# A change to a kernel

A Trainium2 kernel in raw Bass. Each change is traced through the code before it is run; then its result is given, and at the end why.

## The inputs

The reference program's inputs, by name, type and shape:

~~~text
x: float32 [16, 256, 320]
ctx_2048: float32 [16, 256, 512]
fside_S_0: float32 [256]
L0_xattn_Wq: float32 [320, 320]
L0_xattn_Wk: float32 [512, 320]
L0_xattn_Wv: float32 [512, 320]
L0_xattn_Wk_ip: float32 [512, 320]
L0_xattn_Wv_ip: float32 [512, 320]
L0_xattn_Wout: float32 [320, 320]
L0_xattn_bout: float32 [320]
L1_xattn_W_q: float32 [320, 320]
L1_xattn_W_k: float32 [512, 320]
L1_xattn_W_v: float32 [512, 320]
L1_xattn_W_k_ip: float32 [512, 320]
L1_xattn_W_v_ip: float32 [512, 320]
L1_xattn_W_out: float32 [320, 320]
L1_xattn_b_out: float32 [320]
~~~

## The kernel

This version passes the check below. Parts that the changes do not touch are left out, as marked.

~~~python
from contextlib import ExitStack
import concourse.bass as bass
from concourse import mybir
F32 = mybir.dt.float32
F32R = mybir.dt.float32r
I32 = mybir.dt.int32
ALU = mybir.AluOpType
ACT = mybir.ActivationFunctionType
AX = mybir.AxisListType
B, S, C, CD, H, D = 16, 256, 320, 512, 20, 16
T = 256
HG = 4
NGRP = H // HG
SLOT = 32
CK, CC = 112, (0, 112, 208)
TWICE = 3 * CK - C
CO, TWICE_O = (0, 112, 209), 3 * CK - C - 1
MT = [(0, 112), (112, 112), (224, 96)]
OF_GROUP = ((0,), (0, 1), (1,), (1, 2), (2,))
KC = CD // 128
Q_PARTS = (0, 1, 0)
K_PARTS = (0, 0, 1)
KQ, KM = 65, 65
STACKS = 2 * len(Q_PARTS)
LEAD, ROWS = 11, 2
SCALE = float(D) ** -0.5
EPS = 1e-12
ROOT_STEPS, ROOT_SEED = 12, float(0x5f3759df)
NP = 8
S1, G1 = B * H, B * NGRP
T0, T1 = -2 * H, 2 * S1 + 4 * H
NT0, NI0, NV0, TRK0 = 77, T - 77, D + 1, KM + 4
NT, NI, NV, TRK1 = T - 4, 4, D + 6, KM + 2
N2 = NT - 128
NIP = B * NI
NS, NZ = 4, 6
AT0 = dict(q=(-9, -5, -1), k=(-8, -4, 0), spill=(-7, -3, 1), x_in=-22, xts=-14, c_in=-15, cts=-1, tl=2, norm=3, g0=3, tpt=4,
           sem=6, v=(10, 14, 18), xb_in=53, pv_out=HG + 2, sum_in=46, rec=48, rs_out=50, rows_in=(52, 54, 56), mul=(54, 56, 58), hi=(55, 57, 59), lo=(56, 58, 60), om=(64, 67), y=(65, 68), yt=(72, 73), out=69, out_t=74)
AT1 = dict(q=(0, 4, 9), k=(1, 5, 10), spill=(2, 6, 11), x_in=-22, xts=-9, c_in=-15, ctn=-4, cts=-2, v=(6, 8), gr=(12, 13), gl=(13, 14),
           kbd=9, scm=17, vip_in=38, vip=46, cmb=48, rs=((48, 49, 50, 51, 52, 53), (48, 49, 50, 51, 52, 53)), inv=56, f0=60, f2=61, sub=64, tx=65, sum=68, f1=71,
           ptt=72, hst=(74, 76), htl=(75, 77), om=(78, 82), y=(79, 83), out=84, xb_in=66)
NORM, ONCE = -9, -6
ROOTS = tuple(range(2 * H, 2 * H + 32, 4))
FILL0, WV0, WO0 = 4 - H, (-7 - H, -3 - H), -8
WQ_IN, WQ_HI, WQ_LO = S1 - 39, S1 - 35, S1 - 34
WK_IN, WK_HI, WK_LO = S1 - 38, S1 - 33, S1 - 32
WV_IN, WV_HI, WV_LO = S1 - 28, S1 - 24, S1 - 23
WO_IN, WO_HI, WO_LO = S1 + 28, S1 + 32, S1 + 33
MASKS_IN, SMALL, PADS, SEL_IN = S1 - 21, S1 - 19, S1 - 30, S1 - 16
ONES_OF = (S1 - 18, S1 + 2)
def of0(t, off):
    b, r = divmod(t - off, H)
    return b + 1 if r == 0 and 0 <= b + 1 < B else None
def of1(t, off):
    return of0(t - S1, off)
def both(t, off0, off1):
    return [b for b in (of0(t, off0), None if of1(t, off1) is None else B + of1(t, off1)) if b is not None]
def due_group(t, off, lo=0, hi=2 * G1):
    g, r = divmod(t - off, HG)
    return g if r == 0 and lo <= g < hi else None
def stacked(b):
    return 16 * STACKS * b + (16 if b > B else 0)
def mrows(g):
    return 16 * (g // 2 + 1)
class Ring:
    def __init__(self, banks):
        self.banks, self.freed, self.until, self.bank = banks, [None] * len(banks), [T0] * len(banks), {}
    def take(self, key, freed, until, among):
        n = min(range(among), key=lambda i: self.until[i])
        free, self.freed[n], self.until[n] = self.freed[n], freed, until
        self.bank[key] = self.banks[n]
        return self.bank[key], free
def product(e, out, pairs):
    for n, (lhs, rhs) in enumerate(pairs):
        ins = e.matmul(out, lhs, rhs, start=(n == 0), stop=(n == len(pairs) - 1))
    return ins
def product3(e, out, lhs, rhs, cut_l, cut_r, chunks):
    return product(e, out, [(cut_l(lhs[i], c), cut_r(rhs[j], c)) for c in range(chunks) for i, j in ((0, 0), (1, 0), (0, 1))])
def semaphores(nc, ctx, names):
    return {n: ctx.enter_context(nc.semaphore("s_" + n)) for n in names.split()}
def whole(w_dr):
    return w_dr.rearrange("(k p) n -> p k n", p=128)
def build(nc, ctx, a, parts_h, sel_h, rows_h, vall, pv_h, sums_h, x1, x1_t, out):
    def tiles(stack):
        def sb(name, shape, dt=F32):
            return stack.enter_context(nc.sbuf_tensor(name, shape, dt))
        def pair(name, shape):
            return sb(name + "H", shape, F32R), sb(name + "L", shape, F32R)
        return sb, pair
    with ExitStack() as raw:
        sb, _ = tiles(raw)
        WQR, WKR, WVR, WOR = ([sb(f"{n}R{i}", [128, k, C]) for i in range(2)] for n, k in (("WQ", 3), ("WK", KC), ("WV", KC), ("WO", 3)))
    sb, pair = tiles(ctx)
    WQ, WK, WV, WO = pair("WQ", [128, 3, C]), pair("WK", [128, KC, C]), pair("WV", [128, KC, C]), pair("WO", [128, 3, C])
    IDENT, MASK, HALF = sb("IDENT", [128, 128]), sb("MASK", [128, 2]), sb("HALF", [128, 8])
    XT, XTS = sb("XT", [128, 3, S]), pair("XTS", [128, 3, S])
    CT, CTS = sb("CT", [128, KC, T]), pair("CTS", [128, KC, T])
    QKF, PARTS = sb("QKF", [128, 3, 2 * S]), sb("PARTS", [128, 3, 2, 2 * S], F32R)
    QS, KS = sb("QS", [TRK0, H, S], F32R), sb("KS", [TRK0, H, T], F32R)
    MX, MN, NH = sb("MX", [128, 2, 2, 2 * HG]), sb("MN", [128, 2, 2, 4 * HG], F32R), sb("NH", [128, 2, 8 * HG])
    P, PVS = sb("P", [128, NP, 2 * S]), sb("PVS", [128, 2 * S])
    HS, HT, XB = sb("HS", [128, 2, C + 1]), pair("HT", [128, 3, S]), sb("XB", [128, 2, C])
    VB = sb("VB", [128, 2, 2, H, SLOT])
    KIP, RN = sb("KIP", [128, 3, NIP]), sb("RN", [128, 2, NIP])
    ZS = [sb(f"ZS{k}", [128, S]) for k in range(3)]
    with ExitStack() as first:
        sb, pair = tiles(first)
        with ExitStack() as raw:
            WVIR = [raw.enter_context(nc.sbuf_tensor(f"WVIR{i}", [128, KC, C], F32)) for i in range(2)]
        WVI = pair("WVI", [128, KC, C])
        VA, TA, ST = sb("VA", [NT0, 2, H, SLOT]), sb("TA", [128, 2, 2 * S]), sb("ST", [128, 2, 2 * S])
        SN, TMP = sb("SN", [128, 2, 2, NI0]), sb("TMP", [128, 2, 2, NI0])
        G0, TP, TPT, TPM = sb("G0", [NT0, T]), sb("TP", [128, 2, NT0]), sb("TPT", [NT0, S]), sb("TPM", [128, 4, 2])
        sb("in_on1", [128, 1392])
        SUMS, MASKR = sb("SUMS", [80, 2, 128]), sb("MASKR", [80, 128])
        OT, RB = sb("OT", [CK, 2, 2 * S]), sb("RB", [CK, 2, 2 * S])
        YT, IPONE = sb("YT", [128, 3, S]), sb("IPONE", [128, H])
    with ExitStack() as second:
        sb, pair = tiles(second)
        PH, KMASK, KBD = sb("PH", [128, NS, 2 * S], F32R), sb("KMASK", [128, 8, 4]), sb("KBD", [128, 3, 8, 4])
        VMASK, E21 = sb("VMASK", [80, C]), sb("E21", [128, SLOT])
        sb("in_wvi", [128, 32])
        SC, RZ = sb("SC", [128, 3, 2, 80]), sb("RZ", [128, 2, H])
        sb("in_va", [128, 118])
        VIP = sb("VIP", [80, 2, C + 1])
        PM, ZP = sb("PM", [128, 2, 2 * S]), sb("ZP", [128, 2, 2 * S])
        GH, GL = sb("GH", [128, 2, 3, 128], F32R), sb("GL", [128, 2, 3, 128], F32R)
# ... lines 128 to 130 left out
        PT, FM = sb("PT", [80, S]), sb("FM", [128, 3, 2, H])
    ZS += [PVS[:, S:2 * S]]
    def bank(name):
        return ctx.enter_context(nc.psum_tensor(name, [128, 512], F32))
    NAT = [bank(f"NAT{k}") for k in range(2)]
    TR = [bank(f"TR{k}") for k in range(2)]
    PV = bank("PV")
    ring = Ring([bank(f"MISC{k}") for k in range(2)] + [bank("GP")])
    GP = ring.banks[2]
    def take(key, freed, t, slots=None):
        return ring.take(key, freed, t + (slots or (1.3 if t < S1 else 0.8)), 3 if t < S1 - 2 else 2)
    flat = P[:, :, :].rearrange("p r n -> p (r n)")
    ki_raw, vi_raw = (flat[:, n:n + KC * C].rearrange("p (k n) -> p k n", n=C) for n in (0, KC * C))
    CIP, SQ = (flat[:, n:n + KC * NIP].rearrange("p (k n) -> p k n", n=NIP) for n in (2 * KC * C, 2 * KC * C + KC * NIP))
    ONES, VALL = flat[:, 3072:3200], flat[0:NIP, 3200:3200 + C]
# ... lines 146 to 151 left out
    FILLS, PV_OUTS = 8, HG * 16
    block = ctx.enter_context(nc.Block())
    def of_v(b):
        return 3 * min(b, B) + 2 * max(b - B, 0)
    def of_ht(b, i):
        return 3 * b + 3 if b < B else 3 * B + 2 * (b - B) + i + 1
    def heads_of(b):
        return ON1[:, b % 2, :, :].rearrange("p a (h s) -> p a h s", s=NV)
    def tr_free(e, s):
        if s >= 2:
            e.wait_ge(q["sum"] if s - 2 < S1 else q["exp"], s - 1)
    def root_step(e, b, n):
        z, y, w = NRM[:, 0, :, :], NRM[:, 1, :, :], NRM[:, 2, :, :]
        if n == 0:
            if b == 0:
                e.wait_ge(q["ht_lo"], 3 * B)
                e.wait_ge(q["pv"], G1)
            e.wait_ge(q["on"], NGRP * (b + 1))
            e.tensor_scalar(z, heads_of(b)[:, :, :, D + 5], 1e-30, None, ALU.max).then_inc(q["nrm"], 1)
            return
# ... lines 172 to 182 left out
    def parts_low(e, b, m):
        mn, w = MT[m][1], S + T if b < B else S + NT
        e.tensor_tensor(PARTS[0:mn, m, 1, 0:w], QKF[0:mn, m, 0:w], PARTS[0:mn, m, 0, 0:w].bitcast(F32), ALU.subtract).then_inc(q["qk_lo"], 1)
    @block.tensor
    def _(e):
        for t in range(T0, T1):
            g = due_group(t, HG + 5, G1)
            if g is not None:
                k, free = take(("on", g), (q["on"], g - G1 + 1), t, 0.5)
                e.wait_ge(*free)
                e.wait_ge(q["pvs"], g + 1)
                for i in range(2):
                    ins = e.transpose(k[:, i * 128:(i + 1) * 128], PVS[:, i * 128:(i + 1) * 128], IDENT[:, :])
                ins.then_inc(q["ont"], 1)
            b = of0(t, AT0["sem"])
# ... lines 198 to 314 left out
            for i, off in enumerate(AT1["hst"]):
                b = of1(t, off)
                if b is not None:
                    k, free = take(("hst", B + b, i), (q["ht_lo"], of_ht(B + b, i)), t, 1.4)
                    e.wait_ge(*free)
                    if i == 0:
                        e.wait_ge(q["tx"], b + 1)
                        e.wait_ge(q["pt"], b + 1)
                        e.wait_ge(q["vip"], b + 1)
                    for c, c0 in enumerate(CO):
                        e.matmul(k[0:CK, c * 128:(c + 1) * 128], HS[:, i, c0:c0 + CK], IDENT[:, :], start=True, stop=False, is_transpose=True)
                        ins = e.matmul(k[0:CK, c * 128:(c + 1) * 128], VIP[:, b % 2, c0:c0 + CK], PT[:, i * 128:(i + 1) * 128], start=False, stop=True)
                    ins.then_inc(q["hst"], 1)
            for i in range(2):
                for b in both(t, AT0["om"][i], AT1["om"][i]):
# ... lines 330 to 333 left out
                    if i == 0 and b == B:
                        e.wait_ge(q["w1_lo"], 4)
                    e.wait_ge(q["ht_lo"], of_ht(b, i))
                    product3(e, k[:, 0:C], HT, WO, lambda x, c: x[0:CK, c, i * 128:(i + 1) * 128],
                             lambda w, c: w[0:CK, c, :], 3).then_inc(q["om"], 1)
            for i, off in enumerate(AT0["yt"]):
                b = of0(t, off)
                if b is not None:
# ... lines 342 to 344 left out
                    for c, c0 in enumerate(CC):
                        ins = e.transpose(k[0:CK, c * 128:(c + 1) * 128], XB[:, i, c0:c0 + CK], IDENT[:, :])
                    ins.then_inc(q["yt"], 1)
            for m in range(3):
                for b in both(t, AT0["q"][m], AT1["q"][m]):
# ... lines 350 to 415 left out
            if b is not None:
                k, free = take(("scm", b), (q["sc"], b + 1), t)
                e.wait_ge(*free)
                e.wait_ge(q["kbd"], 2 * (b + 1))
                e.wait_ge(q["qk_f"], 3 * (B + b + 1))
                for i in range(2):
                    for m, (_, mn) in enumerate(MT):
                        w = mn // 4
                        ins = e.matmul(k[:, i * 80 + m * 28:i * 80 + m * 28 + w], QKF[0:mn, m, i * 128:(i + 1) * 128],
                                       KBD[0:mn, m, 0:w // 4, :], start=True, stop=True)
                ins.then_inc(q["scm"], 1)
            if t == NORM:
                k, free = take("rnm", (q["rn"], 1), t)
# ... lines 429 to 437 left out
                    ins = product(e, k[0:mn, m * NIP:(m + 1) * NIP], [(ki_raw[:, c, m0:m0 + mn], CIP[:, c, :]) for c in range(KC)])
                ins.then_inc(q["once"], 1)
                k, free = take("vall", (q["once_s"], 3), t)
                e.wait_ge(*free)
                product(e, k[0:NIP, 0:C], [(CIP[:, c, :], vi_raw[:, c, :]) for c in range(KC)]).then_inc(q["once"], 1)
    @block.scalar
    def _(e):
        e.wait_ge(q["w_q"], 48)
        e.wait_ge(q["clear"], 1)
        e.copy(WQ[0][0:CK, :, :], WQR[1][0:CK, :, :]).then_inc(q["w_hi"], 1)
        e.wait_ge(q["x_in"], 48)
        for c in range(3):
            e.copy(XTS[0][0:CK, c, :], XT[0:CK, c, :]).then_inc(q["xt_hi"], 1)
        for t in range(T0, T1):
            g = due_group(t, HG + 5, G1)
            if g is not None:
                b, hg = divmod(g - G1, NGRP)
                if b == 1 and hg == 0:
                    e.wait_ge(q["ht_lo"], 3 * B)
                    e.wait_ge(q["rs_out"], 16 * B)
                if b >= 2 and hg == 0:
                    e.wait_ge(q["tx"], b - 1)
                e.wait_ge(q["ont"], g - G1 + 1)
                e.copy(heads_of(b)[:, :, HG * hg:HG * hg + HG, :],
                       ring.bank["on", g][:, 0:256].rearrange("p (v h s) -> p v h s", v=2, s=SLOT)[:, :, :, 0:NV]).then_inc(q["on"], 1)
            for c, off in enumerate(AT0["hi"]):
                b = of0(t, off)
                if b is not None:
                    n, w = 3 * b + c, CK - c // 2
                    if c == 0:
                        if b:
                            e.wait_ge(q["om"], 2 * b)
                        else:
                            e.wait_ge(q["fill"], FILLS)
                    e.wait_ge(q["num"], 2 * n + 2)
                    e.copy(HT[0][0:w, c, :], OT[0:w, n % 2, 0:S]).then_inc(q["ht_hi"], 1)
            b = of0(t, AT0["sem"])
            if b is not None:
                if b >= 2:
                    e.wait_ge(q["mx"], H * (b - 1))
                    e.wait_ge(q["sum"], H * (b - 1))
                e.wait_ge(q["snm"], b + 1)
                e.copy(SN[:, b % 2, :, :], ring.bank["sn", b][:, 0:2 * NI0].rearrange("p (a t) -> p a t", a=2)).then_inc(q["sn"], 1)
                e.wait_ge(q["stm"], b + 1)
                e.copy(ST[:, b % 2, :], ring.bank["st", b][:, :]).then_inc(q["st"], 1)
            s = t
            if 0 <= s < 2 * S1:
# ... lines 485 to 488 left out
                if s >= NP and s % HG == 0:
                    e.wait_ge(q["pv"], (s - NP) // HG + 1)
                if s < S1:
                    e.wait_ge(q["sum"], s + 1)
                    e.activation(P[:, s % NP, :], TA[:, s % 2, :], ACT.Exp, scale=SCALE).then_inc(q["exp"], 1)
                else:
# ... lines 495 to 500 left out
            for off, lo, hi, width in ((HG + 1, 0, G1, 2 * S), (HG + 3, G1, 2 * G1, S)):
                g = due_group(t, off, lo, hi)
                if g is not None:
                    if 0 < g <= G1:
                        e.wait_ge(q["pv_out"], PV_OUTS * g)
                    elif g:
                        e.wait_ge(q["ont"], g - G1)
                    e.wait_ge(q["pv"], g + 1)
                    e.copy(PVS[:, 0:width], PV[:, 0:width]).then_inc(q["pvs"], 1)
            for m in range(3):
                for b in both(t, AT0["k"][m], AT1["k"][m]):
                    mn, k, w = MT[m][1], ring.bank["qk", b, m], S + T if b < B else S + NT
                    if b and m == 0:
# ... lines 514 to 516 left out
                        else:
                            e.wait_ge(q["scm"], b - B)
                    if b:
                        e.wait_ge(q[f"spilled{m}"], 32 * b)
# ... lines 521 to 530 left out
            if b is not None:
                if b == 0:
                    e.wait_ge(q["store_t"], 48 * B)
                else:
                    e.wait_ge(q["hst"], 2 * b)
                e.wait_ge(q["ptt"], b + 1)
                e.copy(PT[:, :], ring.bank["ptt", b][0:80, 0:S]).then_inc(q["pt"], 1)
            for i in range(2):
                b = of1(t, AT1["hst"][i])
                if b is not None:
                    e.wait_ge(q["om"], 2 * (B + b - 1) + i + 1)
                    e.wait_ge(q["hst"], 2 * b + i + 1)
                    e.copy(HT[0][0:CK, :, i * 128:(i + 1) * 128],
                           ring.bank["hst", B + b, i][0:CK, 0:384].rearrange("p (c q) -> p c q", c=3)).then_inc(q["ht_hi"], 1)
            for i, off in enumerate(AT0["yt"]):
                b = of0(t, off)
                if b is not None:
                    if b and i == 0:
                        e.wait_ge(q["store_t"], 48 * b)
                    e.wait_ge(q["yt"], 2 * b + i + 1)
                    e.copy(YT[0:CK, :, i * 128:(i + 1) * 128],
                           ring.bank["yt", b, i][0:CK, 0:384].rearrange("p (c q) -> p c q", c=3)).then_inc(q["yts"], 1)
            b = of1(t, AT1["scm"])
            if b is not None:
                if b == 0:
                    e.wait_ge(q["pv"], G1 - NGRP)
                if b >= 3:
                    e.wait_ge(q["fu"], 8 * (b - 3) + 2)
                e.wait_ge(q["scm"], b + 1)
                e.mul(SC[:, b % 3, :, :], ring.bank["scm", b][:, 0:160].rearrange("p (a n) -> p a n", a=2), SCALE).then_inc(q["sc"], 1)
            for c in range(3):
                for b in both(t, AT0["xts"] + c, AT1["xts"] + c):
# ... lines 563 to 591 left out
            if b is not None:
                e.wait_ge(*((q["stm"], b) if b else (q["g0z"], 1)))
                e.wait_ge(q["g0"], b + 1)
                e.mul(G0[:, NT0:T], ring.bank["g0", b][0:NT0, 0:NI0], 0.5).then_inc(q["g0s"], 1)
            b = of0(t, AT0["tpt"])
            if b is not None:
                e.wait_ge(q["tpt"], b + 1)
                e.copy(TPT[:, :], ring.bank["tpt", b][0:NT0, 0:S]).then_inc(q["tpts"], 1)
            for n, off in enumerate(AT0["v"]):
                b = of0(t, off)
                if b is not None:
# ... lines 603 to 606 left out
                    if b >= 2 and n == 0:
                        e.wait_ge(q["pv"], NGRP * (b - 1))
                    e.wait_ge(q["vm"], 3 * b + n + 1)
                    src = ring.bank["v", b, n][0:w_n, 0:C].rearrange("p (h d) -> p h d", d=D)
                    if n == 1:
                        e.mul(dst, src, IPONE[:, 0:1]).then_inc(q["v"], 1)
                    else:
                        e.copy(dst, src).then_inc(q["v"], 1)
# ... lines 615 to 625 left out
            for n, off in enumerate(AT1["gr"]):
                b = of1(t, off)
                if b is not None:
# ... lines 629 to 637 left out
                    if n == 0:
                        e.copy(GH[:, p, 0, :], k[:, 0:128]).then_inc(q["gh"], 1)
                        e.mul(GH[:, p, 1, 0:N2], k[:, 128:NT], 2.0).then_inc(q["gh"], 1)
                    else:
                        e.copy(GH[0:N2, p, 2, 0:N2], k[0:N2, 0:N2]).then_inc(q["gh"], 1)
# ... lines 643 to 673 left out
    def _(e):
        e.memset(WQR[1][0:TWICE, 2, :], 0.0).then_inc(q["clear"], 1)
        e.memset(WOR[1][0:TWICE_O, 2, :], 0.0).then_inc(q["clear"], 1)
        e.wait_ge(q["w_hi"], 1)
        e.tensor_tensor(WQ[1][0:CK, :, :], WQR[1][0:CK, :, :], WQ[0][0:CK, :, :].bitcast(F32), ALU.subtract).then_inc(q["w_lo"], 1)
# ... lines 679 to 683 left out
        for t in range(T0, T1):
# ... lines 685 to 701 left out
            for c, off in enumerate(AT0["lo"]):
                b = of0(t, off)
                if b is not None:
                    n, w = 3 * b + c, CK - c // 2
                    if b and c == 0:
                        e.wait_ge(q["om"], 2 * b)
                    e.wait_ge(q["ht_hi"], n + 1)
                    e.tensor_tensor(HT[1][0:w, c, :], OT[0:w, n % 2, 0:S], HT[0][0:w, c, :].bitcast(F32), ALU.subtract).then_inc(q["ht_lo"], 1)
            for i in range(2):
                b = of1(t, AT1["htl"][i])
                if b is not None:
                    b += B
                    e.wait_ge(q["om"], 2 * (b - 1) + i + 1)
                    e.wait_ge(q["ht_hi"], of_ht(b, i))
                    e.tensor_tensor(HT[1][0:CK, :, i * 128:(i + 1) * 128],
                                    ring.bank["hst", b, i][0:CK, 0:384].rearrange("p (c q) -> p c q", c=3),
                                    HT[0][0:CK, :, i * 128:(i + 1) * 128].bitcast(F32), ALU.subtract).then_inc(q["ht_lo"], 1)
            for i in range(2):
                for b in both(t, AT0["y"][i], AT1["y"][i]):
                    if i == 0:
                        e.wait_ge(q["xn_in"], 16 * (b + 1))
                    e.wait_ge(q["om"], 2 * b + i + 1)
                    e.tensor_tensor(XB[:, i, :], ring.bank["om", b, i][:, 0:C], XB[:, i, :], ALU.add).then_inc(q["y"], 1)
            s = t + LEAD
            if 0 <= s < 2 * S1:
# ... lines 727 to 770 left out
            if b is not None:
                if b == 0:
                    e.wait_ge(q["pv"], G1)
                else:
                    e.wait_ge(q["tx"], b)
                e.wait_ge(q["on"], NGRP * (b + 1))
                e.reciprocal(RZ[:, :, :], heads_of(b)[:, :, :, D]).then_inc(q["cmb"], 1)
            F = [FU[:, k, :, :].rearrange("p a (h n) -> p a h n", n=4) for k in range(5)]
            b = of1(t, AT1["inv"])
            if b is not None:
                e.wait_ge(q["nrm"], ROOT_STEPS * (b + 1))
                e.wait_ge(q["cmb"], 2 * b + 1)
                e.scalar_tensor_tensor(NRM[:, 3, :, :], RZ[:, :, :], 1.0 / EPS, NRM[:, 1, :, :], ALU.mult, ALU.min).then_inc(q["cmb"], 1)
            b = of1(t, AT1["f0"])
            if b is not None:
                e.wait_ge(q["cmb"], 2 * b + 2)
                if b:
                    e.wait_ge(q["ptt"], b)
                e.tensor_tensor(F[0], heads_of(b)[:, :, :, D + 1:D + 5], NRM[:, 3, :, :].unsqueeze(3).broadcast_to([128, 2, H, 4]),
                                ALU.mult).then_inc(q["fu"], 1)
            b = of1(t, AT1["f2"])
            if b is not None:
                if b == 0:
                    e.wait_ge(q["store_t"], 48 * B)
                e.wait_ge(q["sc"], b + 1)
                e.wait_ge(q["fu"], 8 * b + 1)
                e.tensor_tensor(FU[:, 2, :, :], FU[:, 0, :, :], SC[:, b % 3, :, :], ALU.add).then_inc(q["fu"], 1)
                e.wait_ge(q["fu"], 8 * b + 2)
                e.tensor_reduce(FM[:, 0, :, :], F[2], AX.X, ALU.max).then_inc(q["fu"], 1)
            b = of1(t, AT1["sub"])
            if b is not None:
                if b:
                    e.wait_ge(q["fexp"], b)
                e.wait_ge(q["fu"], 8 * b + 3)
                e.tensor_tensor(F[3], F[2], FM[:, 0, :, :].unsqueeze(3).broadcast_to([128, 2, H, 4]), ALU.subtract).then_inc(q["fu"], 1)
            b = of1(t, AT1["sum"])
            if b is not None:
                e.wait_ge(q["fexp"], b + 1)
                e.tensor_reduce(FM[:, 1, :, :], F[4], AX.X, ALU.add).then_inc(q["fu"], 1)
                e.wait_ge(q["fu"], 8 * b + 5)
                e.reciprocal(FM[:, 2, :, :], FM[:, 1, :, :]).then_inc(q["fu"], 1)
            b = of1(t, AT1["f1"])
# ... lines 813 to 818 left out
            if b is not None:
                if b:
                    e.wait_ge(q["hst"], 2 * b)
                e.tensor_tensor(HS[:, :, 0:C].rearrange("p a (h d) -> p a h d", d=D), heads_of(b)[:, :, :, 0:D],
                                RZ[:, :, :].unsqueeze(3).broadcast_to([128, 2, H, D]), ALU.mult).then_inc(q["tx"], 1)
            b = of1(t, AT1["kbd"])
            if b is not None:
# ... lines 826 to 829 left out
                if b:
                    e.wait_ge(q["scm"], b)
                own = KIP[:, :, NI * b:NI * b + NI]
                e.tensor_tensor(KBD[0:112, 0:2, :, :], KMASK[0:112, :, :].unsqueeze(1).broadcast_to([112, 2, 8, 4]),
                                own[0:112, 0:2, :].unsqueeze(2).broadcast_to([112, 2, 8, 4]), ALU.mult).then_inc(q["kbd"], 1)
                e.tensor_tensor(KBD[0:96, 2, :, :], KMASK[0:96, :, :], own[0:96, 2, :].unsqueeze(1).broadcast_to([96, 8, 4]),
                                ALU.mult).then_inc(q["kbd"], 1)
            b = of1(t, AT1["ctn"])
            if b is not None:
# ... lines 839 to 844 left out
            if 0 <= s < S1:
# ... lines 846 to 850 left out
                e.wait_ge(q["tr"], s + 1)
                e.tensor_tensor(TA[:, s % 2, :], TR[s % 2][:, :], ST[:, b % 2, :], ALU.add).then_inc(q["sum"], 1)
            s = t - 2 - S1
            if 0 <= s < S1:
# ... lines 855 to 871 left out
            if b is not None:
                if b == 0:
                    e.wait_ge(q["w_rest"], 4 * 16)
                e.wait_ge(q["sum_in"], 16 * (b + 1))
                if b:
                    e.wait_ge(q["rs_out"], 16 * b)
                e.reciprocal(SUMS[:, 1, :], SUMS[:, 0, :]).then_inc(q["rec"], 1)
                e.wait_ge(q["rec"], 2 * b + 1)
                e.tensor_tensor(SUMS[:, 1, :], SUMS[:, 1, :], MASKR[:, :], ALU.mult).then_inc(q["rec"], 1)
            b = of0(t, AT0["tl"])
            if b is not None:
# ... lines 883 to 896 left out
            if t == FILL0:
                e.wait_ge(q["fill0"], 2)
                e.memset(VA[:, :, :, D:D + 1], 1.0).then_inc(q["fill"], 1)
                e.wait_ge(q["w_rest"], 4 * 16)
                e.tensor_copy(VB[:, :, 0, :, D], IPONE[:, :].unsqueeze(1).broadcast_to([128, 2, H])).then_inc(q["fill"], 1)
                e.memset(VB[:, :, 1, :, D:D + 1], 1.0).then_inc(q["fill"], 1)
                e.memset(HS[:, :, C:C + 1], 1.0).then_inc(q["fill"], 1)
# ... lines 904 to 924 left out
            for p, slot in enumerate(ONES_OF):
                if t == slot:
                    e.wait_ge(q["pv"], G1 - NGRP + NGRP * p)
                    e.memset(VB[:, p, 0, :, D:D + 1], 1.0).then_inc(q["vfix"], 1)
                    e.memset(VB[96:128, p, 1, :, 0:D + 1], 0.0).then_inc(q["vfix"], 1)
# ... lines 930 to 938 left out
    def _(e):
# ... lines 940 to 942 left out
        for t in range(T0, T1):
            s = t - 2 - S1
            if 0 <= s < S1:
                if s == 0:
                    e.wait_ge(q["stm"], B)
                if s == NZ - 1:
                    e.wait_ge(q["pv_out"], PV_OUTS * G1)
                if s >= NZ:
                    e.wait_ge(q["pv"], G1 + (s - NZ) // HG + 1)
                e.wait_ge(q["zp"], s + 1)
                e.tensor_tensor(ZS[s % NZ][:, :], ZP[:, s % 2, 0:S], ZP[:, s % 2, S:2 * S], ALU.add).then_inc(q["zs"], 1)
# ... lines 954 to 959 left out
            for c, off in enumerate(AT0["mul"]):
                b = of0(t, off)
                if b is not None:
                    n, w = 3 * b + c, CK - c // 2
                    o = OT[0:w, n % 2, :]
                    e.wait_ge(q[f"rows_in{n % 2}"], 32 * (n // 2 + 1))
                    e.tensor_tensor(o, o, RB[0:w, n % 2, :], ALU.mult).then_inc(q["num"], 1)
                    e.wait_ge(q["num"], 2 * n + 1)
                    e.tensor_tensor(o[:, 0:S], o[:, 0:S], o[:, S:2 * S], ALU.add).then_inc(q["num"], 1)
# ... lines 969 to 984 left out
            if b is not None:
                e.wait_ge(q["vip_in"], 16 * (b + 1))
                e.tensor_tensor(VIP[:, b % 2, 0:C], VIP[:, b % 2, 0:C], VMASK[:, :], ALU.mult).then_inc(q["vip"], 1)
            if t == NORM:
                e.wait_ge(q["w_cip"], 16)
# ... lines 990 to 998 left out
            if t == WO_IN:
                e.wait_ge(q["om"], 2 * B)
                e.memset(WOR[1][0:TWICE_O, 2, :], 0.0).then_inc(q["clear1"], 1)
            if t == WQ_LO:
                e.wait_ge(q["w1_hi"], 1)
# ... lines 1004 to 1023 left out
            if t == S1 + 3:
                e.wait_ge(q["pv"], G1)
                e.memset(VIP[:, :, C:C + 1], 0.0).then_inc(q["ready"], 1)
    @block.sync
    def _(e):
        def load_x(b):
            for c, c0 in enumerate(CC):
                src = a["x_t"][b, c0:c0 + CK, :] if b < B else x1_t[b - B, c0:c0 + CK, :]
                e.dma_start(XT[0:CK, c, :], src).then_inc(q["x_in"], 16)
        def load_ctx(b):
            e.dma_start(CT[:, :, :], a["ctx_t"][b % B].rearrange("(k q) t -> q k t", q=128)).then_inc(q["c_in"], 16)
        def load_rows(dst, w, sem):
            for c, c0 in enumerate(CC):
                e.dma_start(dst[TWICE * (c // 2):CK, c, :], w[c0 + TWICE * (c // 2):c0 + CK, :]).then_inc(sem, 16)
        def load_out(dst, w, bias, sem):
            for c, c0 in enumerate(CC):
                e.dma_start(dst[TWICE_O * (c // 2):CK - c // 2, c, :], w[c0 + TWICE * (c // 2):c0 + CK, :]).then_inc(sem, 16)
            e.dma_start(dst[CK - 1:CK, 2, :], bias).then_inc(sem, 16)
        def spill(b, m):
            m0, mn = MT[m]
            e.wait_ge(q["qk_lo"], 3 * b + m + 1)
            for i in range(2):
                e.dma_start(parts_h[b % 2, i, :, m0:m0 + mn, :].rearrange("j r t -> r j t"),
                            PARTS[0:mn, m, :, i * S:(i + 1) * S].bitcast(F32)).then_inc(q[f"spilled{m}"], 16)
        def stack(b, hg):
            h0, h1 = HG * hg, HG * hg + HG
            for r in range(len(Q_PARTS)):
                for i, dst, parts in ((0, QS, Q_PARTS), (1, KS, K_PARTS)):
                    e.dma_start(dst[16 * r:16 * r + 16, h0:h1, :].bitcast(F32),
                                parts_h[b % 2, i, parts[r], D * h0:D * h1, :].rearrange("(h d) t -> d h t", d=D)).then_inc(q[f"stack{hg}"], 16)
        load_rows(WQR[1], a["L0_xattn_Wq"], q["w_q"])
        load_x(0)
# ... lines 1056 to 1072 left out
        e.wait_ge(q["sel_h"], 32)
        e.dma_start(KS[KM:TRK0, :, :].bitcast(F32), sel_h[0:4, :].unsqueeze(1).broadcast_to([4, H, T])).then_inc(q["sel"], 16)
        e.wait_ge(q["clear"], 3)
        e.wait_ge(q["clear_q"], 1)
        for t in range(T0, T1):
# ... lines 1078 to 1084 left out
            if g is not None:
                hg, n = g % NGRP, 2 if g < G1 else 1
                e.wait_ge(q[f"mxw{g % 2}"], mrows(g))
                e.dma_start(QS[KM:KM + 2 * n, HG * hg:HG * hg + HG, :].bitcast(F32),
                            rows_h[g % 2].rearrange("(part grp c) q -> part grp (c q)", part=2, grp=2)[:, 0:n, :]
                            .rearrange("part grp q -> (part grp) q") if n == 2 else
                            rows_h[g % 2].rearrange("(part grp c) q -> part grp (c q)", part=2, grp=2)[:, 0, :]).then_inc(q[f"mrow{g % 2}"], 16)
            g = due_group(t, -4 * HG)
            if g is not None:
                b, hg = divmod(g, NGRP)
                for m in OF_GROUP[hg]:
                    e.wait_ge(q[f"spilled{m}"], 32 * (b + 1))
                if b:
                    e.wait_ge(q["tr"], HG * (g - NGRP) + HG)
                stack(b, hg)
                if b == B:
                    e.dma_start(KS[KM:TRK1, HG * hg:HG * hg + HG, :].bitcast(F32),
                                sel_h[4:6, :].unsqueeze(1).broadcast_to([2, HG, T])).then_inc(q[f"stack{hg}"], 16)
            g = due_group(t, AT0["pv_out"], 0, G1)
            if g is not None:
                b, hg = divmod(g, NGRP)
                if b >= 2 and hg == 0:
                    e.wait_ge(q["ht_lo"], 3 * (b - 1))
                e.wait_ge(q["pvs"], g + 1)
                for j in range(HG):
                    e.dma_start(pv_h[b % 2, HG * hg + j], PVS[SLOT * j:SLOT * j + D + 1, :]).then_inc(q["pv_out"], 16)
            b = of0(t, AT0["sum_in"])
            if b is not None:
                e.wait_ge(q["pv_out"], PV_OUTS * NGRP * (b + 1))
                if b:
                    e.wait_ge(q["rec"], 2 * b)
                e.dma_start(SUMS[:, 0, :], pv_h[b % 2, :, D, :].rearrange("h (k n) -> h k n", k=4)).then_inc(q["sum_in"], 16)
            b = of0(t, AT0["rs_out"])
            if b is not None:
                e.wait_ge(q["rec"], 2 * b + 2)
                e.dma_start(sums_h[b % 2], SUMS[:, 1, :]).then_inc(q["rs_out"], 16)
            for c, off in enumerate(AT0["rows_in"]):
                b = of0(t, off)
                if b is not None:
                    n, h0, h1, p0 = 3 * b + c, (0, 7, 14)[c], (7, 14, H)[c], (0, 0, TWICE_O)[c]
                    rows = D * (h1 - h0)
                    if n >= 2:
                        e.wait_ge(q["ht_lo"], n - 1)
                    if c == 0:
                        e.wait_ge(q["rs_out"], 16 * (b + 1))
                    e.dma_start(OT[p0:p0 + rows, n % 2, :], pv_h[b % 2, h0:h1, 0:D, :]).then_inc(q[f"rows_in{n % 2}"], 16)
                    e.dma_start(RB[p0:p0 + rows, n % 2, :], sums_h[b % 2, 4 * h0:4 * h1, :].rearrange("(h k) n -> h (k n)", k=4).unsqueeze(1)
                                .broadcast_to([h1 - h0, D, 2 * S])).then_inc(q[f"rows_in{n % 2}"], 16)
            for m in range(3):
                for b in both(t, AT0["spill"][m], AT1["spill"][m]):
                    if b >= 2:
                        for hg in (g for g in range(NGRP) if m in OF_GROUP[g]):
                            e.wait_ge(q[f"stack{hg}"], stacked(b - 1))
                    spill(b, m)
            if t == ONCE:
                e.wait_ge(q["once_s"], 3)
                e.dma_start(vall, VALL).then_inc(q["vall_out"], 16)
            b = of1(t, AT1["vip_in"])
            if b is not None:
                if b < 2:
                    e.wait_ge(q["ready"], 4)
                if b:
                    e.wait_ge(q["vip"], b)
                if b >= 2:
                    e.wait_ge(q["hst"], 2 * (b - 1))
                e.dma_start(VIP[:, b % 2, 0:C], vall[NI * b:NI * b + NI, :].unsqueeze(0).broadcast_to([H, NI, C])).then_inc(q["vip_in"], 16)
            b = of0(t, AT0["xb_in"])
            if b is not None:
                if b:
                    e.wait_ge(q["store"], 16 * b)
                    e.wait_ge(q["yt"], 2 * b)
                e.dma_start(XB[:, :, :], a["x"][b].rearrange("(a q) c -> q a c", q=128)).then_inc(q["xn_in"], 16)
            b = of1(t, AT1["xb_in"])
            if b is not None:
                e.wait_ge(q["store"], 16 * (B + b))
                if b == 0:
                    e.wait_ge(q["yt"], 2 * B)
                e.dma_start(XB[:, :, :], x1[b].rearrange("(a q) c -> q a c", q=128)).then_inc(q["xn_in"], 16)
            b = of0(t, AT0["out"])
            if b is not None:
                e.wait_ge(q["y"], 2 * b + 2)
                e.dma_start(x1[b].rearrange("(a q) c -> q a c", q=128), XB[:, :, :]).then_inc(q["store"], 16)
            b = of1(t, AT1["out"])
            if b is not None:
                e.wait_ge(q["y"], 2 * (B + b) + 2)
                e.dma_start(out[b].rearrange("(a q) c -> q a c", q=128), XB[:, :, :]).then_inc(q["store"], 16)
            b = of0(t, AT0["out_t"])
            if b is not None:
                e.wait_ge(q["yts"], 2 * b + 2)
                for c, c0 in enumerate(CC):
                    e.dma_start(x1_t[b, c0 + TWICE * (c // 2):c0 + CK, :], YT[TWICE * (c // 2):CK, c, :]).then_inc(q["store_t"], 16)
            b = of0(t, AT0["x_in"])
            if b is not None and b > 1:
                e.wait_ge(q["xt_lo"], 3 * b)
                load_x(b)
            b = of1(t, AT1["x_in"])
            if b is not None:
                e.wait_ge(q["xt_lo"], 3 * (B + b))
                e.wait_ge(q["store_t"], 48 * min(b + 12, B))
                load_x(B + b)
            b = of0(t, AT0["c_in"])
            if b:
                e.wait_ge(q["ct_lo"], b)
                e.wait_ge(q["g0"], b)
                load_ctx(b)
            b = of1(t, AT1["c_in"])
            if b is not None:
                e.wait_ge(q["ct_lo"], B + b)
                if b == 0:
                    e.wait_ge(q["g0"], B)
                load_ctx(B + b)
            if t == WQ_IN:
                e.wait_ge(q["qk"], 3 * B)
                load_rows(WQR[1], a["L1_xattn_W_q"], q["w1_q"])
            if t == WK_IN:
                e.dma_start(WKR[1][:, :, :], whole(a["L1_xattn_W_k"])).then_inc(q["w1_k"], 16)
            if t == WV_IN:
                e.wait_ge(q["vm"], 3 * B - 2)
                e.dma_start(WVR[1][:, :, :], whole(a["L1_xattn_W_v"])).then_inc(q["w1_v"], 16)
            if t == MASKS_IN:
                e.wait_ge(q["vm"], 3 * B)
                e.dma_start(KMASK[:, :, :], a["kmask"]).then_inc(q["w1_m"], 16)
                e.dma_start(VMASK[:, :], a["vmask"]).then_inc(q["w1_m"], 16)
            if t == WO_IN:
                e.wait_ge(q["om"], 2 * B)
                load_out(WOR[1], a["L1_xattn_W_out"], a["bias1"], q["w1_o"])
        e.wait_ge(q["store"], 32 * B)
        e.wait_ge(q["store_t"], 48 * B)
        for hg in range(NGRP):
            e.wait_ge(q[f"stack{hg}"], stacked(2 * B))
def program(nc, a, out):
    x1 = nc.dram_tensor("x1", (B, S, C), F32, kind="Internal").ap()
    x1_t = nc.dram_tensor("x1_t", (B, C, S), F32, kind="Internal").ap()
    parts = nc.dram_tensor("qk_parts", (2, 2, 2, C, S), F32, kind="Internal").ap()
    sel = nc.dram_tensor("row_sel", (6, T), F32, kind="Internal").ap()
    rows = nc.dram_tensor("max_rows", (2, 32, 128), F32, kind="Internal").ap()
    vall = nc.dram_tensor("v_ip", (B * 4, C), F32, kind="Internal").ap()
    pv = nc.dram_tensor("head_rows", (2, H, D + 1, 2 * S), F32, kind="Internal").ap()
    sums = nc.dram_tensor("head_sums", (2, 4 * H, 128), F32, kind="Internal").ap()
    with ExitStack() as ctx:
        build(nc, ctx, a, parts, sel, rows, vall, pv, sums, x1, x1_t, out)
def kernel(**inputs):
    import numpy as np
    import concourse.bacc as _bacc
    from concourse.bass_utils import run_bass_kernel_spmd as _run
    arr = {k: np.ascontiguousarray(v) for k, v in inputs.items()}
    ctx2048 = arr.pop("ctx_2048")
    arr["x_t"] = np.ascontiguousarray(arr["x"].transpose(0, 2, 1))
    arr["ctx_t"] = np.ascontiguousarray(ctx2048.transpose(0, 2, 1))
    arr["ctx_ip_t"] = np.ascontiguousarray(ctx2048[:, -4:, :].transpose(2, 0, 1).reshape(CD, B * 4))
    arr["bias0"] = np.ascontiguousarray(arr.pop("L0_xattn_bout").reshape(1, C))
    arr["bias1"] = np.ascontiguousarray(arr.pop("L1_xattn_b_out").reshape(1, C))
    arr["ident"] = np.eye(128, dtype=np.float32)
    for n, nt in ((0, 77), (1, T - 4)):
        s = np.zeros((2, 2 - n, T), np.float32)
        s[:, 0, :nt] = 1
# ... lines 1241 to 1244 left out
    arr["mask_rows"] = np.ascontiguousarray(np.tile(np.concatenate([np.ones((2, 128), np.float32), arr["fside_S_0"].reshape(2, 128)]), (H, 1)))
# ... lines 1246 to 1251 left out
    for name, v in arr.items():
        arrays[f"in_{name}"] = v
        args[name] = nc.dram_tensor(f"in_{name}", v.shape, mybir.dt.from_np(v.dtype), kind="ExternalInput").ap()
    out = nc.dram_tensor("out_0", (B, S, C), F32, kind="ExternalOutput").ap()
# ... lines 1256 to 1259 left out
~~~

## The check

Each version is built for the chip and then run in the instruction-level simulator with its race detector on. The run must end, and the outputs must be finite and agree with the reference within bounds. A version can fail by a data race, a semaphore race, a deadlock, NaN or inf, wrong values, a read of memory that it has not written, or a refusal by the build. The simulator fills memory that was never written with NaN and refuses most reads of bytes that still belong to an earlier tile. The race detector takes semaphore waits and drains, with what follows from them, as order. Queue order serves between TensorE's matmuls and transposes, except in the row-tile case below; on another engine it does not order a compute instruction's write after an earlier compute instruction's read, whatever the distance. It also counts as data races, when nothing orders them, two engines on one PSUM bank and 32-partition quadrant, reads included; two matmuls from different row tiles of one tiling mode into one bank and quadrant; and two Pool instructions in which different Q7 cores both read or both write the same 16 partitions, the cores being counted from each operand's start partition. A wait on an engine's compute instruction covers its earlier compute instructions. Most reads of SBUF or PSUM bytes last written under another tensor's name are refused, padding included.

## Change 1, to the kernel above

~~~diff
--- before.py
+++ after.py
@@ -35,9 +35,11 @@
 NIP = B * NI
 NS, NZ = 4, 6
 AT0 = dict(q=(-9, -5, -1), k=(-8, -4, 0), spill=(-7, -3, 1), x_in=-22, xts=-14, c_in=-15, cts=-1, tl=2, norm=3, g0=3, tpt=4,
-           sem=6, v=(10, 14, 18), xb_in=53, pv_out=HG + 2, sum_in=46, rec=48, rs_out=50, rows_in=(52, 54, 56), mul=(54, 56, 58), hi=(55, 57, 59), lo=(56, 58, 60), om=(64, 67), y=(65, 68), yt=(72, 73), out=69, out_t=74)
+           sem=6, v=(10, 14, 18), xb_in=65,
+           sum_in=46, rec=50, rs_out=52, rows_in=(56, 57, 64), mul=(60, 61, 68), hi=(62, 63, 70), lo=(63, 64, 71),
+           om=(74, 77), y=(75, 78), yt=(82, 83), out=79, out_t=84)
 AT1 = dict(q=(0, 4, 9), k=(1, 5, 10), spill=(2, 6, 11), x_in=-22, xts=-9, c_in=-15, ctn=-4, cts=-2, v=(6, 8), gr=(12, 13), gl=(13, 14),
-           kbd=9, scm=17, vip_in=38, vip=46, cmb=48, rs=((48, 49, 50, 51, 52, 53), (48, 49, 50, 51, 52, 53)), inv=56, f0=60, f2=61, sub=64, tx=65, sum=68, f1=71,
+           kbd=9, scm=17, vip_in=38, vip=46, cmb=48, rs=((51, 52, 53, 54, 55, 56), (51, 52, 53, 54, 55, 56)), inv=57, f0=60, f2=61, sub=64, tx=65, sum=68, f1=71,
            ptt=72, hst=(74, 76), htl=(75, 77), om=(78, 82), y=(79, 83), out=84, xb_in=66)
 NORM, ONCE = -9, -6
 ROOTS = tuple(range(2 * H, 2 * H + 32, 4))
@@ -45,7 +47,7 @@
 WQ_IN, WQ_HI, WQ_LO = S1 - 39, S1 - 35, S1 - 34
 WK_IN, WK_HI, WK_LO = S1 - 38, S1 - 33, S1 - 32
 WV_IN, WV_HI, WV_LO = S1 - 28, S1 - 24, S1 - 23
-WO_IN, WO_HI, WO_LO = S1 + 28, S1 + 32, S1 + 33
+WO_IN, WO_HI, WO_LO = S1 + 36, S1 + 41, S1 + 42
 MASKS_IN, SMALL, PADS, SEL_IN = S1 - 21, S1 - 19, S1 - 30, S1 - 16
 ONES_OF = (S1 - 18, S1 + 2)
 def of0(t, off):
@@ -453,13 +455,32 @@
             if g is not None:
                 b, hg = divmod(g - G1, NGRP)
                 if b == 1 and hg == 0:
-                    e.wait_ge(q["ht_lo"], 3 * B)
                     e.wait_ge(q["rs_out"], 16 * B)
                 if b >= 2 and hg == 0:
                     e.wait_ge(q["tx"], b - 1)
                 e.wait_ge(q["ont"], g - G1 + 1)
                 e.copy(heads_of(b)[:, :, HG * hg:HG * hg + HG, :],
                        ring.bank["on", g][:, 0:256].rearrange("p (v h s) -> p v h s", v=2, s=SLOT)[:, :, :, 0:NV]).then_inc(q["on"], 1)
+            g = due_group(t, HG + 2, 0, G1)
+            if g is not None:
+                b, hg = divmod(g, NGRP)
+                if b >= 3 and hg == 0:
+                    e.wait_ge(q["ht_lo"], 3 * (b - 2))
+                e.wait_ge(q["pvs"], g + 1)
+                for j in range(HG):
+                    e.dma_start(pv_h[b % 3, HG * hg + j], PVS[SLOT * j:SLOT * j + D + 1, :]).then_inc(q["pv_out"], 16)
+            for c, off in enumerate(AT0["rows_in"]):
+                b = of0(t, off)
+                if b is not None:
+                    n, h0, h1, p0 = 3 * b + c, (0, 7, 14)[c], (7, 14, H)[c], (0, 0, TWICE_O)[c]
+                    rows = D * (h1 - h0)
+                    if n >= 2:
+                        e.wait_ge(q["ht_lo"], n - 1)
+                    if c == 0:
+                        e.wait_ge(q["rs_out"], 16 * (b + 1))
+                    e.dma_start(OT[p0:p0 + rows, n % 2, :], pv_h[b % 3, h0:h1, 0:D, :]).then_inc(q[f"rows_in{n % 2}"], 16)
+                    e.dma_start(RB[p0:p0 + rows, n % 2, :], sums_h[b % 2, 4 * h0:4 * h1, :].rearrange("(h k) n -> h (k n)", k=4).unsqueeze(1)
+                                .broadcast_to([h1 - h0, D, 2 * S])).then_inc(q[f"rows_in{n % 2}"], 16)
             for c, off in enumerate(AT0["hi"]):
                 b = of0(t, off)
                 if b is not None:
@@ -1100,36 +1121,16 @@
                 if b == B:
                     e.dma_start(KS[KM:TRK1, HG * hg:HG * hg + HG, :].bitcast(F32),
                                 sel_h[4:6, :].unsqueeze(1).broadcast_to([2, HG, T])).then_inc(q[f"stack{hg}"], 16)
-            g = due_group(t, AT0["pv_out"], 0, G1)
-            if g is not None:
-                b, hg = divmod(g, NGRP)
-                if b >= 2 and hg == 0:
-                    e.wait_ge(q["ht_lo"], 3 * (b - 1))
-                e.wait_ge(q["pvs"], g + 1)
-                for j in range(HG):
-                    e.dma_start(pv_h[b % 2, HG * hg + j], PVS[SLOT * j:SLOT * j + D + 1, :]).then_inc(q["pv_out"], 16)
             b = of0(t, AT0["sum_in"])
             if b is not None:
                 e.wait_ge(q["pv_out"], PV_OUTS * NGRP * (b + 1))
                 if b:
                     e.wait_ge(q["rec"], 2 * b)
-                e.dma_start(SUMS[:, 0, :], pv_h[b % 2, :, D, :].rearrange("h (k n) -> h k n", k=4)).then_inc(q["sum_in"], 16)
+                e.dma_start(SUMS[:, 0, :], pv_h[b % 3, :, D, :].rearrange("h (k n) -> h k n", k=4)).then_inc(q["sum_in"], 16)
             b = of0(t, AT0["rs_out"])
             if b is not None:
                 e.wait_ge(q["rec"], 2 * b + 2)
                 e.dma_start(sums_h[b % 2], SUMS[:, 1, :]).then_inc(q["rs_out"], 16)
-            for c, off in enumerate(AT0["rows_in"]):
-                b = of0(t, off)
-                if b is not None:
-                    n, h0, h1, p0 = 3 * b + c, (0, 7, 14)[c], (7, 14, H)[c], (0, 0, TWICE_O)[c]
-                    rows = D * (h1 - h0)
-                    if n >= 2:
-                        e.wait_ge(q["ht_lo"], n - 1)
-                    if c == 0:
-                        e.wait_ge(q["rs_out"], 16 * (b + 1))
-                    e.dma_start(OT[p0:p0 + rows, n % 2, :], pv_h[b % 2, h0:h1, 0:D, :]).then_inc(q[f"rows_in{n % 2}"], 16)
-                    e.dma_start(RB[p0:p0 + rows, n % 2, :], sums_h[b % 2, 4 * h0:4 * h1, :].rearrange("(h k) n -> h (k n)", k=4).unsqueeze(1)
-                                .broadcast_to([h1 - h0, D, 2 * S])).then_inc(q[f"rows_in{n % 2}"], 16)
             for m in range(3):
                 for b in both(t, AT0["spill"][m], AT1["spill"][m]):
                     if b >= 2:
@@ -1180,7 +1181,7 @@
             b = of1(t, AT1["x_in"])
             if b is not None:
                 e.wait_ge(q["xt_lo"], 3 * (B + b))
-                e.wait_ge(q["store_t"], 48 * min(b + 12, B))
+                e.wait_ge(q["store_t"], 48 * min(b + 11, B))
                 load_x(B + b)
             b = of0(t, AT0["c_in"])
             if b:
@@ -1219,7 +1220,7 @@
     sel = nc.dram_tensor("row_sel", (6, T), F32, kind="Internal").ap()
     rows = nc.dram_tensor("max_rows", (2, 32, 128), F32, kind="Internal").ap()
     vall = nc.dram_tensor("v_ip", (B * 4, C), F32, kind="Internal").ap()
-    pv = nc.dram_tensor("head_rows", (2, H, D + 1, 2 * S), F32, kind="Internal").ap()
+    pv = nc.dram_tensor("head_rows", (3, H, D + 1, 2 * S), F32, kind="Internal").ap()
     sums = nc.dram_tensor("head_sums", (2, 4 * H, 128), F32, kind="Internal").ap()
     with ExitStack() as ctx:
         build(nc, ctx, a, parts, sel, rows, vall, pv, sums, x1, x1_t, out)
~~~

### Trace

1. The hunks, in order.
   - AT0 retimed: `xb_in` 65, `rec` 50, `rs_out` 52, `rows_in` (56, 57, 64), `mul`, `hi`, `lo`, `om` (74, 77), `yt` (82, 83), `out` 79, `out_t` 84.
   - AT1 `rs` starts at 51 and `inv` is 57. `f2=61` and `ptt=72` stay.
   - `WO_IN`, `WO_HI`, `WO_LO` become S1 + 36, 41, 42.
   - ScalarE drops `e.wait_ge(q["ht_lo"], 3 * B)` ahead of the ON1 copy at b == 1, and gains the `pv_out` and `rows_in` DMAs.
   - Sync loses both DMA blocks, and SUMS is read from `pv_h[b % 3]`.
   - The layer-1 `x_in` wait becomes `48 * min(b + 11, B)`.
   - `head_rows` has 3 slots.

2. Clock. `of0` gives t = off + 20(b−1) and `of1` gives t = 320 + off + 20(b−1). The last layer-0 batch, b = 15, runs at off + 280. Layer-1 batch 0 runs at off + 300.

3. `pv_h` with three slots: is a slot reused too early? Batch b waits `ht_lo` ≥ 3(b−2), so batches up to b−3 are finished. For b = 3 the wait is 3, which is batch 0's last `lo`. That `lo` follows `num`, which follows `rows_in`, so the reads have landed. `lo` of b−3 runs at 20b−9 and the write at 20b+6. The slot is safe.

4. `pv_out` on ScalarE: can `sum_in`'s wait on 320(b+1) be met by a later group? The PVS copy of group g waits `PV_OUTS * g` before its own `pv_out` is issued, so only one group is in flight. The Trainium skill says that the full count of 16 per DMA means landed. That holds.

5. `sums_h[b % 2]`: sync used to pass the `ht_lo` waits of `rows_in` before `rs_out`, and those waits have gone. Is the overwrite still ordered? `rs_out` of b waits `rec` 2b+2. VectorE issues `rec` at 30+20b, after its `lo` for b−2, c = 2, at 11+20b. That `lo` waited for `ht_hi`, hence for `num` and `rows_in`. Order survives through VectorE.

6. OT and RB: `rows_in` n waits `ht_lo` n−1. At c = 2 ScalarE at slot 64 waits for `lo` at 63, which needs ScalarE's own `hi` at 62. That closes. The parity semaphores receive 32 per use, with the next use held behind `ht_lo`.

7. Output side. `xb_in` at 45+20b needs the `out` of b−1, at 39+20b, and `yt` at 43+20b. Layer-1 `load_x(b)` at 278+20b needs 48(b+11): the `out_t` of batch b+10 is at 264+20b and batch b+11 is at 284+20b. Every issued increment is required, so no later one can stand in.

8. The dropped `ht_lo` wait. Group 85 copies at t = 349, while the last `hi` on the same queue is at 350, so keeping the wait would have blocked ScalarE on itself. Whether ON1's second half overlaps OT depends on the left-out allocation lines (128 to 130). That stays open.

9. Root step for b = 0 waits `ht_lo` ≥ 48. The last `lo` is at 351 and `rs` is now at 351; the call site is left out, but the `lo` block stands early in VectorE's loop. The new time meets it.

10. `WO_IN` = 356, but the last layer-0 `om` is at 77 + 280 = 357. GpSimd and sync wait one slot ahead of TensorE. GpSimd's `zs` block precedes that wait, so index 34 is already done at 356. The left-out TensorE lines decide whether 357 needs more. By the copy times a layer-1 PV group would run near 4g+7, that is 355 and 359. No cycle is shown here.

11. Waits on `store_t` that were not retimed. The last `out_t` moved from 354 to 84 + 280 = 364. PT's `e.wait_ge(q["store_t"], 48 * B)` is at 372, which is later. The other one is in VectorE's `f2`: `if b == 0: e.wait_ge(q["store_t"], 48 * B)`, at t = 320 + 61 − 20 = 361. VectorE therefore stops at 361 for a DMA that sync issues at 364. Formerly 354 came before 361.

12. Can the others reach 364 with VectorE stopped inside 361? Sync's `out_t` for b = 15 waits `yts` ≥ 32. The 32nd `yts` is ScalarE's copy at i = 1, t = 83 + 280 = 363, and it waits on TensorE's `yt` at 363.

13. ScalarE at t = 363 first meets the PVS block: `(HG + 3, G1, 2 * G1, S)` gives g = (363 − 7)/4 = 89. `e.wait_ge(q["pv"], g + 1)` therefore asks for 90. That block stands above the `yts` copy in the same iteration, so `yts` 32 requires PV of group 89.

14. Group 89 covers layer-1 heads 36 to 39. ZS is released by `e.wait_ge(q["pv"], G1 + (s - NZ) // HG + 1)`, so PV consumes ZS of its four heads. ZS for head 39 is written by GpSimd at t = 361 after `e.wait_ge(q["zp"], s + 1)`, that is `zp` ≥ 40.

15. Who raises `zp` to 40? VectorE's per-head block `s = t - 2 - S1` reaches s = 39 at t = 361, and it stands below the `f2` block in the loop. Its body (lines 855 to 871) is left out. It has GpSimd's own `zs` timing, and no printed line elsewhere increments `zp`. Read as the ZP producer, it lies behind the blocked wait.

16. The cycle: VectorE `f2` at 361 waits `store_t` 768. Sync `out_t` waits `yts` 32. ScalarE at 363 waits `pv` 90. TensorE's PV of group 89 waits ZS 39. GpSimd waits `zp` 40, which VectorE would give only after `f2`. Completion speed cannot help, because every link is program order or a semaphore.

17. Is there slack? `zp` for head 38 came at t = 360, so exactly one head of the group is missing. Had `out_t` fallen before ScalarE's 363 copy, it would close. It does not, since `yt` i = 1 is itself at 363.

18. Weighing. Steps 3 to 7 and 9 close. Step 8 is an open possible race and step 10 is tight. The `f2` wait closes a cycle on every schedule, provided the left-out VectorE block produces `zp`, as its place and index suggest. The forecast is a hang near t = 361 to 364, with ON1 over OT as the lesser possibility.

Verdict before the run: it deadlocks (chance of passing: 21 in 100).

### Result

The version deadlocked.

~~~text
DeadlockException: Deadlock detected!
simulate(): machine quiescent with 21 timeline(s) still parked — deadlock:
  Core 0: SP waits for PL, PL waits for DVE, DVE waits for SP.
  Core 0: SP is stuck at I-32591 (DMACopy, kernel.py:1067): s_qk_lo (Sem135) is 57 
~~~

## Trying a fix

Step 11 found this fault. The message's "DVE waits for SP" is `f2` at t = 361 wanting `store_t` 768; SP, at `s_qk_lo` 57, wants 58 for layer-1 batch 3's first spill at 362, before `out_t` at 364; Pool likely lacks `zp` 40. The rest is cut. In this cure, which keeps the `store_t` wait, `f2` does not precede `out_t`.

~~~diff
--- before.py
+++ after.py
@@ -40,5 +40,5 @@
            om=(74, 77), y=(75, 78), yt=(82, 83), out=79, out_t=84)
 AT1 = dict(q=(0, 4, 9), k=(1, 5, 10), spill=(2, 6, 11), x_in=-22, xts=-9, c_in=-15, ctn=-4, cts=-2, v=(6, 8), gr=(12, 13), gl=(13, 14),
-           kbd=9, scm=17, vip_in=38, vip=46, cmb=48, rs=((51, 52, 53, 54, 55, 56), (51, 52, 53, 54, 55, 56)), inv=57, f0=60, f2=61, sub=64, tx=65, sum=68, f1=71,
+           kbd=9, scm=17, vip_in=38, vip=46, cmb=48, rs=((51, 52, 53, 54, 55, 56), (51, 52, 53, 54, 55, 56)), inv=57, f0=60, f2=64, sub=64, tx=65, sum=68, f1=71,
            ptt=72, hst=(74, 76), htl=(75, 77), om=(78, 82), y=(79, 83), out=84, xb_in=66)
 NORM, ONCE = -9, -6
~~~

With `f2=64` VectorE waits at 364, after `zp` 40 at 361 and, likely, all that SP needs for the spill at 362 and `out_t` at 364. The `f2` block stands above `sub`, so both fit one slot, and no PSUM bank is taken differently. The `store_t` wait stays. Risks are a left-out producer below `f2` that SP still needs in slot 364, and the open overlap of ON1 with OT. A pass is more likely than not. Chance of passing: 72 in 100.

The patched version passed the check.

The pass confirms that the cycle is gone with `f2` at 364, the slot of the last layer-0 `out_t`. It does not confirm `zp` as Pool's missing count; that, and the forecast on what SP needs, guessed at left-out lines. The patched version was not run on a chip. The patch cures the fault and keeps the `store_t` wait. It gives up the three slots between `f2` and `sub`. Moving `yt` and `out_t` earlier was not tried.

## Why change 1 failed

The rule comes from the code: each engine takes its waits in program order, so a wait is safe only if the engine that must meet it can get there without work that stands behind the wait. The same wait stood in the earlier passing kernel, protected there because 354 came before 361. A chip would hang too: the Trainium skill on debugging hangs names unsatisfiable semaphore waits as a cause.

The trace in hindsight. The forecast was right, and step 11 decided it. Step 16's "Sync `out_t` waits `yts` 32" is false for this run: sync parks earlier, in `spill` at 362, so the reported cycle has three engines, with no TensorE or ScalarE link. Step 12 tested whether sync could reach 364 and overlooked that spill. Step 17 overlooked it too: an `out_t` at 362 would precede the 363 copy, yet it stands below the spill in sync's loop and would not be reached. Steps 14 to 16 rested on the left-out VectorE block for `zp`; the message confirms that Pool waits for VectorE, but does not name the semaphore. The patched version still lacks the wait of step 8 and keeps the lines doubted in step 10, so the checker found no race or cycle there.

To carry over. When a change moves a producer later in a slot-timed schedule, list every wait on its semaphore and compare its slot with the producer's new last slot. Then check what the producing engine must pass before it issues the producer, including what stands above it in the same slot.
